# Attention phase: logits moved one step earlier, the two scratch PSUM banks reassigned, scratch work issued before the context matmul

A Trainium2 kernel in raw Bass, reviewed for correctness before it was run.

## The reference

~~~python
import numpy as np
import jax
import jax.numpy as jnp
def _softmax(x, axis=-1):
    return jax.nn.softmax(x, axis=axis)
def _gelu(x):
    return jax.nn.gelu(x, approximate=True)
def _silu(x):
    return jax.nn.silu(x)
def _sigmoid(x):
    return jax.nn.sigmoid(x)
def _layernorm(x, axis=-1, eps=1e-05):
    m = jnp.mean(x, axis=axis, keepdims=True)
    v = jnp.var(x, axis=axis, keepdims=True)
    return (x - m) / jnp.sqrt(v + eps)
def _scatter_add(tgt, idx, src, axis=0):
    return tgt.at[idx].add(src)
def _segment_sum(src, seg, n):
    return jax.ops.segment_sum(src, seg, n)
kernel_name = 'mk_adaln_ffn_d1_seqx_r4_c89a0a'
def setup_inputs(seed: int=0):
    np.random.seed(seed)
    _w = jnp.asarray
    def _rec_inputs():
        import jax
        import jax.numpy as jnp
        _rk = jax.random.key(seed)
        x = 7.22e-05 + 1 * jax.random.normal(jax.random.fold_in(_rk, 1), (16, 256, 512), jnp.float32)
        _lenS = 256 - jax.random.randint(jax.random.fold_in(_rk, 7), (16,), 0, max(1, 256 // 4) + 1, jnp.int32)
        _lenS2 = 256 - jax.random.randint(jax.random.fold_in(_rk, 8), (16,), 0, max(1, 256 // 4) + 1, jnp.int32)
        cond_2048 = jax.random.bernoulli(jax.random.fold_in(_rk, 11), 0.5063, (16, 512)).astype(jnp.float32)
        return (x, cond_2048)
    x, cond_2048 = _rec_inputs()
    def _L0_cond_setup():
        import jax, jax.numpy as jnp
        import numpy as np
        NH = 8
        NEG = -1e+30
        key = jax.random.key(seed)
        k1, k2, k3, k4 = jax.random.split(key, 4)
        B, D, T = (4, 256, 512)
        x = jax.random.normal(k1, (B, D, T), dtype=jnp.float32)
        mask = jax.random.randint(k2, (B, T), 0, 2).astype(jnp.float32)
        lim = float(np.sqrt(6.0 / (D + D)))
        Wq = jax.random.uniform(k3, (D, D), dtype=jnp.float32, minval=-lim, maxval=lim)
        Wo = jax.random.uniform(k4, (D, D), dtype=jnp.float32, minval=-lim, maxval=lim)
        return {'x': x, 'mask': mask, 'Wq': Wq, 'Wo': Wo}
    _L0_cond_all = _L0_cond_setup()
    _L0_cond_in = {k: v for k, v in _L0_cond_all.items() if k in ('Wq', 'Wo')}
    del _L0_cond_all
    def _L0_ffn_setup():
        import jax, jax.numpy as jnp
        import numpy as np
        B, S, D, I, E, K = (4, 256, 512, 256, 8, 2)
        key = jax.random.key(seed)
        ks = jax.random.split(key, 7)
        def w(k, shape, fan_in):
            return jax.random.normal(k, shape, dtype=jnp.float32) * fan_in ** (-0.5)
        return {'hidden_states': jax.random.normal(ks[0], (B, S, D), dtype=jnp.float32), 'router_w': w(ks[1], (D, E), D), 'gate_up_w': w(ks[2], (E, D, 2 * I), D), 'down_w': w(ks[3], (E, I, D), I), 'shared_gate_w': w(ks[4], (D, I), D), 'shared_up_w': w(ks[5], (D, I), D), 'shared_down_w': w(ks[6], (I, D), I)}
    _L0_ffn_all = _L0_ffn_setup()
    _L0_ffn_in = {k: v for k, v in _L0_ffn_all.items() if k in ('router_w', 'gate_up_w', 'down_w', 'shared_gate_w', 'shared_up_w', 'shared_down_w')}
    del _L0_ffn_all
    return {'x': x, 'cond_2048': cond_2048, 'L0_cond_Wq': _L0_cond_in['Wq'], 'L0_cond_Wo': _L0_cond_in['Wo'], 'L0_ffn_router_w': _L0_ffn_in['router_w'], 'L0_ffn_gate_up_w': _L0_ffn_in['gate_up_w'], 'L0_ffn_down_w': _L0_ffn_in['down_w'], 'L0_ffn_shared_gate_w': _L0_ffn_in['shared_gate_w'], 'L0_ffn_shared_up_w': _L0_ffn_in['shared_up_w'], 'L0_ffn_shared_down_w': _L0_ffn_in['shared_down_w']}
def reference(x, cond_2048, L0_cond_Wq, L0_cond_Wo, L0_ffn_router_w, L0_ffn_gate_up_w, L0_ffn_down_w, L0_ffn_shared_gate_w, L0_ffn_shared_up_w, L0_ffn_shared_down_w):
    import jax
    import jax.numpy as jnp
    def _L0_cond_ref(x, mask, Wq, Wo):
        import jax, jax.numpy as jnp
        import numpy as np
        NH = 8
        NEG = -1e+30
        B, D, T = x.shape
        dk = D // NH
        scale = 1.0 / jnp.sqrt(jnp.asarray(dk, x.dtype))
        xt = jnp.transpose(x, (0, 2, 1))
        q = xt @ Wq.T
        qh = q.reshape(B, T, NH, dk).transpose(0, 2, 1, 3)
        scores = scale * jnp.einsum('bhqd,bhkd->bhqk', qh, qh)
        cmask = mask[:, None, None, :]
        rmask = mask[:, None, :, None]
        logits = (scores * cmask + (1.0 - cmask) * NEG) * rmask
        attn = jax.nn.softmax(logits, axis=-1)
        ctx = jnp.einsum('bhqk,bhkd->bhqd', attn, qh)
        ctx = ctx.transpose(0, 2, 1, 3).reshape(B, T, D)
        out = ctx @ Wo.T
        return jnp.transpose(out, (0, 2, 1))
    def _L0_ffn_ref(hidden_states, router_w, gate_up_w, down_w, shared_gate_w, shared_up_w, shared_down_w):
        import jax, jax.numpy as jnp
        import numpy as np
        B, S, D, I, E, K = (4, 256, 512, 256, 8, 2)
        Bb, Ss, Dd = hidden_states.shape
        x = hidden_states.reshape(-1, Dd)
        T = x.shape[0]
        shared = jax.nn.silu(x @ shared_gate_w) * (x @ shared_up_w) @ shared_down_w
        logits = x @ router_w
        top_val, top_idx = jax.lax.top_k(logits, K)
        probs = jnp.zeros_like(logits).at[jnp.arange(T)[:, None], top_idx].set(jax.nn.sigmoid(top_val))
        xin = probs.T[:, :, None] * x[None]
        gu = jnp.einsum('etd,edf->etf', xin, gate_up_w)
        gate, up = jnp.split(gu, 2, axis=-1)
        h = jax.nn.silu(gate) * up
        expert_out = jnp.einsum('eti,eid->etd', h, down_w)
        combined = shared + expert_out.sum(axis=0)
        return combined.reshape(Bb, Ss, Dd)
    x = x + _L0_ffn_ref(_L0_cond_ref(x, cond_2048, L0_cond_Wq, L0_cond_Wo), L0_ffn_router_w, L0_ffn_gate_up_w, L0_ffn_down_w, L0_ffn_shared_gate_w, L0_ffn_shared_up_w, L0_ffn_shared_down_w)
    return x
_drawn_inputs = setup_inputs
def setup_inputs(seed=0):
    import zlib
    import numpy as np
    out = dict(_drawn_inputs(seed))
    spreads = {}
    factors = {}
    for name, (base, spread) in spreads.items():
        noise = np.random.default_rng([zlib.crc32(name.encode()), seed]).standard_normal(out[name].shape)
        drawn = base * np.exp(spread * noise) if base else spread * noise
        out[name] = jnp.asarray(drawn.astype(out[name].dtype))
    for name, factor in factors.items():
        out[name] = (out[name] * factor).astype(out[name].dtype)
    return out
~~~

## The kernel before

This version passed the check below.

Parts that the change does not touch are left out, as marked.

~~~python
from contextlib import ExitStack
import numpy as np
import concourse.bass as bass
from concourse import mybir
ALU = mybir.AluOpType
ACT = mybir.ActivationFunctionType
AX = mybir.AxisListType
F32 = mybir.dt.float32
F32R = mybir.dt.float32r
I32 = mybir.dt.int32
P = 128
BANK = 512
DK = 32
NEG = -1e30
LOWEST = -3.0e38
FIRST, MIDDLE, LAST = range(3)
MISC = [("k1_0", 0, 0), ("q1_0", 1, 1), ("k1_1", 2, 0), ("prev_ctx1_1", 3, 1), ("q1_1", 4, 0), ("max0_1", 4, 1), ("next_q0", 5, 0),
        ("prev_normed1", 6, 1), ("prev_hid0", 6, 0), ("prev_hid1", 7, 1), ("k1_2", 9, 1),
        ("q1_2", 10, 0), ("prev_hidT0", 10, 1), ("ctx0_0", 11, 0), ("k1_3", 12, 1), ("max1_0", 12, 0),
        ("q1_3", 13, 1), ("prev_hidT1", 14, 0),
        ("k0_0", 16, 0), ("q0_0", 17, 1), ("k0_1", 18, 0), ("ctx0_1", 19, 1), ("q0_1", 20, 0), ("max1_1", 20, 1),
        ("normed0", 22, 1), ("prev_router", 22, 0), ("next_q1", 23, 0), ("k0_2", 25, 1), ("q0_2", 26, 0),
        ("ctx1_0", 27, 0), ("k0_3", 28, 1), ("next_max0_0", 28, 0), ("q0_3", 29, 1)]
MISC_SETUP = [("wqT", 0), ("woT", 1), ("maskT", 0), ("q0", 0)]     + [(f"s0{c}_{h}", i) for h in range(4) for i, c in enumerate("kq")] + [("q1", 0), ("max0", 1)]
MISC_TAIL = [("tail_ctx1", 0), ("tail_normed", 1), ("tail_hid0", 0), ("tail_hid1", 1), ("tail_hidT0", 1),
             ("tail_hidT1", 0), ("tail_router", 1)]
BANK_OF = dict([(m[0], m[-1]) for m in MISC + MISC_SETUP + MISC_TAIL])
def misc_list(kind):
    return [m for m in MISC
            if not (kind == FIRST and m[0].startswith("prev"))
            and not (kind == LAST and (m[0].startswith("next") or m[0][:2] in ("k0", "q0")))]
def in_bank(uses, name):
    return [m[0] for m in uses if m[-1] == BANK_OF[name]]
def misc_count(b, kind, name):
    before = len(in_bank(MISC_SETUP, name))
    if kind != FIRST:
        before = before + len(in_bank(misc_list(FIRST), name)) + len(in_bank(misc_list(MIDDLE), name)) * (b - 1)
    return before + in_bank(misc_list(kind), name).index(name)
def setup_count(name):
    return in_bank(MISC_SETUP, name).index(name)
def tail_count(rows, name):
    return len(in_bank(MISC_SETUP, name)) + len(in_bank(misc_list(FIRST), name)) + len(in_bank(misc_list(LAST), name)) \
        + len(in_bank(misc_list(MIDDLE), name)) * (rows - 2) + in_bank(MISC_TAIL, name).index(name)
def fp32r(value):
    return float((np.float32(value).view(np.uint32) & np.uint32(0xFFFFF000)).view(np.float32))
def build(nc, x, cond, wq, wo, router_w, gate_up_w, down_w, sh_gate_w, sh_up_w, sh_down_w, out, stop_after=9):
    B, D, T = x.shape
    E, _, F2 = gate_up_w.shape
    I = F2 // 2
    KD = D // P
    KT = T // P
    NQ = T // P
    G = D // P
    TOKENS = B * D
    TT = TOKENS // P
    SCALE = float(DK) ** -0.5
    assert T == BANK and KD == G == 2
    ctx = ExitStack()
    with ctx:
        def sb(name, shape, dt=F32):
            return ctx.enter_context(nc.sbuf_tensor(name, shape, dt))
        def sem(name):
            return ctx.enter_context(nc.semaphore(name))
        bank = [ctx.enter_context(nc.psum_tensor(f"bank{i}", [P, BANK], F32)) for i in range(8)]
        hidden = nc.dram_tensor("hidden_dram", [TOKENS, T], F32)
# ... lines 66 to 72 left out
        def sb(name, shape, dt=F32):
            return attention.enter_context(nc.sbuf_tensor(name, shape, dt))
        HPU = 4
        NJ = HPU * NQ
        BIAS_ROWS = 5
        MASK_ONE = 2.0 ** 50
        MASK_NEG = fp32r(NEG / SCALE / BIAS_ROWS / MASK_ONE)
        R_MASK, R_MAX = 3 * DK, 3 * DK + BIAS_ROWS
        K_MAX, K_ALL = R_MAX, R_MAX + 2
# ... lines 82 to 96 left out
        vals = [sb(f"vals{g}", [P, NQ, HPU, 2 * DK]) for g in range(G)]
        row_max = [sb(f"row_max{g}", [P, NJ]) for g in range(G)]
        max_hi = sb("max_hi", [2 * NQ, P], F32R)
        max_lo = sb("max_lo", [2 * NQ, P], F32R)
# ... lines 101 to 116 left out
        emptied = [sem(f"misc_emptied{i}") for i in range(2)]
        vals_ready = sem("vals_ready")
        cols_cleared = sem("cols_cleared")
        mask_copied = sem("mask_copied")
        cols_ready = sem("cols_ready")
        qm_ready = sem("qm_ready")
        hi_ready = sem("hi_ready")
        logits_written = sem("logits_written")
        logits_reduced = sem("logits_reduced")
        max_hi_ready = sem("max_hi_ready")
        keys_written = sem("keys_written")
        probs_ready = sem("probs_ready")
        weighed = sem("weighed")
        ctx_copied = sem("ctx_copied")
        inv_ready = sem("inv_ready")
        hidden_stored = sem("hidden_stored")
        pool_waits_passed = sem("pool_waits_passed")
        sp_waits_passed = sem("sp_waits_passed")
        block = attention.enter_context(nc.Block())
        def rows(eng, body):
            body(0, FIRST)
            with eng.Fori(1, B - 1) as b:
                body(b, MIDDLE)
            body(B - 1, LAST)
        def is_int(n, m):
            return isinstance(n, int) and n == m
        def tail(name):
            return tail_count(B, name)
        def four(m):
            return m[:, :].rearrange("p (k c) -> p k c", c=P)
        @block.sync
        def _(sp):
            def load_max(b, g, two, name, count):
                i = BANK_OF[name]
                sp.wait_ge(emptied[i], count + 1)
                for i, part in enumerate((max_hi, max_lo)):
                    dst = q_stack[g][R_MAX + i:R_MAX + i + 1, 2 * two:2 * two + 2, :]
                    sp.dma_start(dst.bitcast(F32).rearrange("o h (q p) -> o (h q) p", p=P), part[:, :].bitcast(F32))\
                        .then_inc(max_loaded[g], 16)
            def store_hidden(b, copied):
                for i in range(2):
                    sp.wait_ge(emptied[i], copied[i])
                    sp.sem_inc(sp_waits_passed, 1)
                sp.dma_start(hidden[bass.ds(b * D, D), :].rearrange("(k p) t -> p k t", p=P), hid[:, :, :])\
                    .then_inc(hidden_stored, 16)
            sp.sem_inc(hidden_stored, 16)
            sp.dma_start(w_nat[:, 0, :, :], wq.rearrange("(m p) d -> p m d", p=P)).then_inc(weights_loaded[0], 16)
            sp.dma_start(x_row[:, :, :], x[0].rearrange("(k p) t -> p k t", p=P)).then_inc(x_loaded, 16)
            sp.dma_start(mask_nat[:, :], cond.rearrange("b (q p) -> (b q) p", p=P)).then_inc(mask_loaded, 16)
            sp.dma_start(w_nat[:, 1, :, :], wo.rearrange("(m p) d -> p m d", p=P)).then_inc(weights_loaded[1], 16)
            sp.dma_start(router_sb[:, :, :], router_w.rearrange("(k p) e -> p k e", p=P)).then_inc(router_loaded, 16)
            load_max(0, 0, 0, "max0", setup_count("max0"))
            for dst, src in zip(shared_in, (sh_gate_w, sh_up_w)):
                sp.dma_start(dst[:, :, :], src.rearrange("(k p) i -> p k i", p=P)).then_inc(shared_loaded, 16)
            sp.dma_start(shared_out[:, :, :], sh_down_w.rearrange("(k p) d -> p k d", p=P)).then_inc(shared_loaded, 16)
            def body(b, kind):
                if kind != LAST:
                    sp.wait_ge(qm_ready, 2 * b + 2)
                    sp.sem_inc(sp_waits_passed, 1)
                    sp.dma_start(x_row[:, :, :], x[bass.ds(b + 1, 1)].rearrange("o (k p) t -> p (o k) t", p=P))\
                        .then_inc(x_loaded, 16)
                load_max(b, 0, 1, "max0_1", misc_count(b, kind, "max0_1"))
                if kind != FIRST:
                    store_hidden(b - 1, [misc_count(b, kind, f"prev_hid{i}") + 1 for i in range(2)])
                load_max(b, 1, 0, "max1_0", misc_count(b, kind, "max1_0"))
                load_max(b, 1, 1, "max1_1", misc_count(b, kind, "max1_1"))
                if kind != LAST:
                    load_max(b + 1, 0, 0, "next_max0_0", misc_count(b, kind, "next_max0_0"))
            rows(sp, body)
            store_hidden(B - 1, [tail(f"tail_hid{i}") + 1 for i in range(2)])
            sp.wait_ge(hidden_stored, 16 * B + 16)
        @block.gpsimd
        def _(pool):
# ... lines 190 to 193 left out
            def split(b, g, name, copied):
# ... lines 195 to 199 left out
                pool.wait_ge(mask_copied, u + 1)
                pool.wait_ge(emptied[BANK_OF[name]], copied)
                nc.gpsimd.tensor_tensor(qm[:, :, :], q_nat[:, :, :],
                                        mask_now[:, :].unsqueeze(2).broadcast_to([P, NQ, P]), ALU.mult)\
                    .then_inc(qm_ready, 1)
                m = mask_now[:, :].unsqueeze(2).unsqueeze(3).broadcast_to([P, NQ, HPU, BIAS_ROWS])
                nc.gpsimd.tensor_scalar(q_cols[g][:, :, :, R_MASK:R_MAX], m, MASK_ONE, None, ALU.mult)\
                    .then_inc(cols_ready, 1)
                nc.gpsimd.tensor_scalar(k_cols[g][:, :, :, R_MASK:R_MAX], m, -MASK_NEG, MASK_NEG, ALU.mult, ALU.add)\
# ... lines 209 to 211 left out
                for cols, at in ((q_cols[g], DK), (k_cols[g], 2 * DK)):
                    nc.gpsimd.tensor_tensor(cols[:, :, :, at:at + DK], whole, q_cols[g][:, :, :, 0:DK], ALU.subtract)\
                        .then_inc(cols_ready, 1)
            def values(u, g, steps_before):
                if steps_before is not None:
                    pool.wait_ge(weighed, steps_before)
                    pool.sem_inc(pool_waits_passed, 1)
                nc.gpsimd.tensor_copy(vals[g][:, :, :, 0:DK], q_nat[:, :, :].rearrange("p k (h d) -> p k h d", h=HPU))\
                    .then_inc(vals_ready, 1)
            pool.wait_ge(cols_cleared, 4)
            pool.wait_ge(emptied[BANK_OF["maskT"]], setup_count("maskT") + 1)
            split(0, 0, "q0", setup_count("q0") + 1)
            values(0, 0, None)
            split(0, 1, "q1", setup_count("q1") + 1)
            def body(b, kind):
                values(2 * b + 1, 1, None if kind == FIRST else 2 * NJ * b)
                if kind != LAST:
                    split(b + 1, 0, "next_q0", misc_count(b, kind, "next_q0") + 1)
                    values(2 * b + 2, 0, 2 * NJ * b + NJ)
                    split(b + 1, 1, "next_q1", misc_count(b, kind, "next_q1") + 1)
            rows(pool, body)
        @block.tensor
        def _(pe):
# ... lines 235 to 257 left out
            def turn_normed(m, name, count):
                pe.wait_ge(emptied[BANK_OF[name]], count)
                return turn_blocks(m, lambda k: ctx_nat[:, k, :, :].rearrange("p h d -> p (h d)"), NQ)
            def hidden_half(m, e, copied):
                pe.wait_ge(emptied[BANK_OF["prev_normed1"]], copied)
                for g in range(G):
                    last = nc.tensor.matmul(m[:, :], woT[:, g, e * P:(e + 1) * P], ctxn[:, g, :],
                                            start=(g == 0), stop=(g == G - 1))
                return last
            def turn_hidden(m, e, copied):
                pe.wait_ge(emptied[BANK_OF[f"prev_hid{e}"]], copied)
                return turn_blocks(m, lambda k: hid[:, e, k * P:(k + 1) * P], KT)
            def route(m, copied):
                for e in range(KD):
                    pe.wait_ge(emptied[BANK_OF[f"prev_hidT{e}"]], copied[e])
                    for k in range(KT):
                        last = nc.tensor.matmul(m[:, e * E:(e + 1) * E], hidT[:, e, k, :], router_sb[:, k, :],
                                                start=(k == 0), stop=(k == KT - 1))
                return last
            def use(name, count, f, *args):
                i = BANK_OF[name]
                if not is_int(count, 0):
                    pe.wait_ge(emptied[i], count)
                f(misc[i], *args).then_inc(written[i], 1)
            def use_misc(b, kind, slot):
                for name, s, _ in misc_list(kind):
                    if s != slot:
                        continue
                    c = misc_count(b, kind, name)
                    u = 2 * b
                    done = lambda n: misc_count(b, kind, n) + 1
                    job = {
                        "prev_ctx1_1": (turn_ctx, u - 1, 1), "ctx0_0": (turn_ctx, u, 0),
                        "ctx0_1": (turn_ctx, u, 1), "ctx1_0": (turn_ctx, u + 1, 0),
                        "max0_1": (turn_max, u, 0, 1), "max1_0": (turn_max, u + 1, 1, 0),
                        "max1_1": (turn_max, u + 1, 1, 1), "next_max0_0": (turn_max, u + 2, 0, 0),
                        "prev_normed1": (turn_normed, "prev_ctx1_1", "prev_ctx1_1"), "normed0": (turn_normed, "ctx0_1", "ctx0_1"),
                        "next_q0": (project_q, b + 1, 0), "next_q1": (project_q, b + 1, 1)}
                    if name[1] in "01" and name[0] in "qk":
                        h, g = int(name[-1]), int(name[1])
                        j = (turn_cols, u + 1 if g else u + 2, (q_cols if name[0] == "q" else k_cols)[g], h)
                    elif name.startswith("prev_hid") or name == "prev_router":
                        if name == "prev_router":
                            j = (route, [done("prev_hidT0"), done("prev_hidT1")])
                        elif "T" in name:
                            j = (turn_hidden, int(name[-1]), done(f"prev_hid{name[-1]}"))
                        else:
                            j = (hidden_half, int(name[-1]), done("prev_normed1"))
                    else:
                        j = job[name]
                        if j[0] is turn_normed:
                            j = (turn_normed, j[1], done(j[2]))
                    use(name, c, *j)
            def find_logits(u, g, two, i):
                n = 4 * NQ * u + 2 * NQ * two + i
                h, q = 2 * two + i // NQ, i % NQ
                if not (isinstance(n, int) and n < 2):
                    pe.wait_ge(logits_reduced, n - 1)
                nc.tensor.matmul(logit_bank[i % 2][:, :], q_stack[g][0:K_MAX, h, q * P:(q + 1) * P],
                                 k_stack[g][0:K_MAX, h, :], start=True, stop=True).then_inc(logits_written, 1)
            def stack_ready(name, count):
                pe.wait_ge(emptied[BANK_OF[name]], count + 1)
            def head_and_block(j):
                two, k, h = j // (2 * NQ), (j // 2) % NQ, j % 2
                return two, k, 2 * two + h, h
            def find_keys(b, g, j):
                n = NJ * (2 * b + g) + j
                two, k, h, _ = head_and_block(j)
                if j == 2:
                    pe.wait_ge(vals_ready, 2 * b + g + 1)
                if j % (2 * NQ) == 0:
                    pe.wait_ge(max_loaded[g], 64 * b + 32 * (two + 1))
                if not (isinstance(n, int) and n < 2):
                    pe.wait_ge(probs_ready, n - 1)
                nc.tensor.matmul(key_bank[j % 2][:, :], k_stack[g][0:K_ALL, h, k * P:(k + 1) * P],
                                 q_stack[g][0:K_ALL, h, :], start=True, stop=True).then_inc(keys_written, 1)
            def weigh(u, g, j):
                n = NJ * u + j
                two, k, h, half = head_and_block(j)
                pe.wait_ge(probs_ready, n + 1)
                if k == 0 and half == 0:
                    if not (isinstance(u, int) and 2 * u + two < 2):
                        pe.wait_ge(ctx_copied, 2 * u + two - 1)
                nc.tensor.matmul(ctx_bank[two][half * 64:half * 64 + 64, :], vals[g][:, k, h, :],
                                 probsT[j % 4][:, :], start=(k == 0), stop=(k == NQ - 1)).then_inc(weighed, 1)
            pe.wait_ge(ident_ready, 1)
            for i, name in enumerate(("wqT", "woT")):
                pe.wait_ge(weights_loaded[i], 16)
                last = None
                for k in range(KD):
                    for m in range(KD):
                        c = k * D + m * P
                        last = turn(misc[BANK_OF[name]][:, c:c + P], w_nat[:, i, m, k * P:(k + 1) * P])
                last.then_inc(written[BANK_OF[name]], 1)
            pe.wait_ge(mask_loaded, 16)
            use("maskT", setup_count("maskT"), lambda m: turn(m[:, 0:B * NQ], mask_nat[:, :], B * NQ))
            pe.wait_ge(emptied[BANK_OF["wqT"]], 1)
            use("q0", setup_count("q0"), project_q, 0, 0)
            for name, _ in MISC_SETUP:
                if name.startswith("s0"):
                    use(name, setup_count(name), turn_cols, 0, (q_cols if name[2] == "q" else k_cols)[0], int(name[-1]))
                if name == "q1":
                    use(name, setup_count(name), project_q, 0, 1)
            for name, _ in MISC_SETUP:
                if name.startswith("s0"):
                    stack_ready(name, setup_count(name))
            for i in range(2 * NQ):
                find_logits(0, 0, 0, i)
            use("max0", setup_count("max0"), turn_max, 0, 0, 0)
            pe.wait_ge(router_loaded, 16)
            pe.wait_ge(ones_ready, G)
            pe.wait_ge(emptied[BANK_OF["woT"]], setup_count("woT") + 1)
            def body(b, kind):
                for s in range(2 * NJ):
                    g, j = divmod(s, NJ)
                    u = 2 * b + g
                    last_unit = kind == LAST and g == 1
                    if j in (0, 2) and (kind != FIRST or g == 1):
                        h = 2 + j // 2
                        if g == 1:
                            for c in "kq":
                                stack_ready(f"{c}1_{h}", misc_count(b, kind, f"{c}1_{h}"))
                    if j in (8, 10) and not last_unit:
                        h = (j - 8) // 2
                        for c in "kq":
                            name = f"{c}1_{h}" if g == 0 else f"{c}0_{h}"
                            stack_ready(name, misc_count(b, kind, name))
                    def logits(i):
                        if j % 8 < NQ:
                            if j < 8:
                                find_logits(u, g, 1, 2 * j + i)
                            elif not last_unit:
                                find_logits(u + 1, 1 - g, 0, 2 * (j - 8) + i)
                    logits(0)
                    find_keys(b, g, j)
                    logits(1)
                    if kind != FIRST or s >= 2:
                        if j >= 2:
                            weigh(u, g, j - 2)
                        else:
                            weigh(u - 1, 1 - g, j - 2 + NJ)
                    use_misc(b, kind, s)
            rows(pe, body)
            u = 2 * B - 1
            for j in (NJ - 2, NJ - 1):
                weigh(u, 1, j)
            use("tail_ctx1", tail("tail_ctx1"), turn_ctx, u, 1)
            use("tail_normed", tail("tail_normed"), turn_normed, "tail_ctx1", tail("tail_ctx1") + 1)
            for e in range(2):
                use(f"tail_hid{e}", tail(f"tail_hid{e}"), hidden_half, e, tail("tail_normed") + 1)
            for e in range(2):
                use(f"tail_hidT{e}", tail(f"tail_hidT{e}"), turn_hidden, e, tail(f"tail_hid{e}") + 1)
            use("tail_router", tail("tail_router"), route, [tail(f"tail_hidT{e}") + 1 for e in range(2)])
        @block.scalar
        def _(act):
            def empty(name, count, dst, view=lambda m: m[:, :]):
                i = BANK_OF[name]
                act.wait_ge(written[i], count + 1)
                nc.scalar.activation(dst, view(misc[i]), ACT.Copy).then_inc(emptied[i], 1)
            def empty_q(name, count, u):
                if not is_int(u, 0):
                    act.wait_ge(qm_ready, u)
                    act.wait_ge(vals_ready, u)
                empty(name, count, q_nat[:, :, :], four)
            def upper(u, g):
                act.wait_ge(qm_ready, u + 1)
                whole = qm[:, :, :].rearrange("p k (h d) -> p k h d", h=HPU)
                for cols, at in ((q_cols[g], 0), (q_cols[g], 2 * DK), (k_cols[g], 0), (k_cols[g], DK)):
                    nc.scalar.activation(cols[:, :, :, at:at + DK].bitcast(F32R), whole, ACT.Copy)\
                        .then_inc(hi_ready, 1)
            def empty_stack(name, count, stack, h):
                empty(name, count, stack[:, h, :])
            def upper_max(name, count, n):
                i = BANK_OF[name]
                act.wait_ge(written[i], count + 1)
                if not is_int(n, 0):
# ... lines 434 to 439 left out
            def exp(n, j):
                act.wait_ge(keys_written, n + 1)
                if not (isinstance(n, int) and n < 4):
                    act.wait_ge(weighed, n - 3)
                nc.scalar.activation(probsT[j % 4][:, :], key_bank[j % 2][:, :], ACT.Exp, scale=SCALE)\
                    .then_inc(probs_ready, 1)
            def copy_ctx(u, two):
                act.wait_ge(weighed, NJ * u + 2 * NQ * (two + 1))
                nc.scalar.activation(ctx_raw[two][:, :], ctx_bank[two][:, :], ACT.Copy).then_inc(ctx_copied, 1)
            def empty_misc(b, kind, slot):
                for name, s, _ in misc_list(kind):
                    if s != slot:
                        continue
                    c = misc_count(b, kind, name)
                    if name in ("next_q0", "next_q1"):
                        empty_q(name, c, 2 * b + 2 + int(name[-1]))
                    elif name[0] == "k":
                        empty_stack(name, c, k_stack[int(name[1])], int(name[-1]))
                    elif name == "prev_normed1":
                        empty(name, c, ctxn[:, 1, :])
                    elif name == "normed0":
                        empty(name, c, ctxn[:, 0, :])
                    elif name == "prev_hid0":
                        act.wait_ge(hidden_stored, 16 * b)
                        empty(name, c, hid[:, 0, :])
                    elif name == "prev_hidT0":
                        empty(name, c, hidT[:, 0, :, :], four)
                    elif name == "max0_1":
                        upper_max(name, c, (b, 0, 0))
                    elif name == "max1_0":
                        upper_max(name, c, (b, 0, 1))
                    elif name == "max1_1":
                        upper_max(name, c, (b, 1, 0))
                    elif name == "next_max0_0":
                        upper_max(name, c, (b, 1, 1))
            empty("wqT", 0, wqT[:, :, :], lambda m: m[:, :].rearrange("p (k c) -> p k c", k=KD))
# ... lines 476 to 485 left out
            def body(b, kind):
                for s in range(2 * NJ):
                    g, j = divmod(s, NJ)
                    exp(NJ * (2 * b + g) + j, j)
                    if j == 1 and (kind != FIRST or g == 1):
                        copy_ctx(2 * b + g - 1, 1)
                    if j == 2 * NQ + 1:
                        copy_ctx(2 * b + g, 0)
                    empty_misc(b, kind, s)
                    if j == 7 and kind != LAST:
                        upper(2 * b + 2 + g, g)
            rows(act, body)
            copy_ctx(2 * B - 1, 1)
            empty("tail_normed", tail("tail_normed"), ctxn[:, 1, :])
            act.wait_ge(hidden_stored, 16 * B)
            empty("tail_hid0", tail("tail_hid0"), hid[:, 0, :])
            empty("tail_hidT0", tail("tail_hidT0"), hidT[:, 0, :, :], four)
        @block.vector
        def _(dve):
            def empty(name, count, dst, view=lambda m: m[:, :]):
                i = BANK_OF[name]
                dve.wait_ge(written[i], count + 1)
                nc.vector.tensor_copy(dst, view(misc[i])).then_inc(emptied[i], 1)
            def reduce(u, g, two, i):
                dve.wait_ge(logits_written, 4 * NQ * u + 2 * NQ * two + i + 1)
                c = 2 * NQ * two + i
                nc.vector.tensor_reduce(row_max[g][:, c:c + 1], logit_bank[i % 2][:, :], AX.X, ALU.max)\
                    .then_inc(logits_reduced, 1)
            def lower_max(name, count, n):
                i = BANK_OF[name]
                dve.wait_ge(max_hi_ready, n + 1)
                nc.vector.scalar_tensor_tensor(out=max_lo[:, :], in0=misc[i][0:2 * NQ, 0:P], scalar=-1.0,
                                               in1=max_hi[:, :].bitcast(F32), op0=ALU.mult, op1=ALU.subtract)\
                    .then_inc(emptied[i], 1)
            def normalise(name, count, u, two):
                i = BANK_OF[name]
                n = 2 * u + two
                v = misc[i][:, :].rearrange("p (k h c) -> p k h c", k=NQ, h=2)
# ... lines 524 to 529 left out
            def empty_misc(b, kind, slot):
                for name, s, _ in misc_list(kind):
                    if s != slot:
                        continue
                    c = misc_count(b, kind, name)
                    if name[0] == "q":
                        empty(name, c, q_stack[int(name[1])][:, int(name[-1]), :])
                    elif name == "prev_hid1":
                        dve.wait_ge(hidden_stored, 16 * b)
                        empty(name, c, hid[:, 1, :])
                    elif name == "prev_hidT1":
                        empty(name, c, hidT[:, 1, :, :], four)
                    elif name == "prev_router":
                        empty(name, c, logits_all[:, bass.ds((b - 1) * KD, KD), :],
                              lambda m: m[:, 0:KD * E].rearrange("p (k e) -> p k e", k=KD))
                    elif name == "max0_1":
                        lower_max(name, c, 4 * b + 1)
                    elif name == "max1_0":
                        lower_max(name, c, 4 * b + 2)
                    elif name == "max1_1":
                        lower_max(name, c, 4 * b + 3)
                    elif name == "next_max0_0":
                        lower_max(name, c, 4 * b + 4)
                    elif name == "prev_ctx1_1":
                        normalise(name, c, 2 * b - 1, 1)
                    elif name == "ctx0_0":
                        normalise(name, c, 2 * b, 0)
                    elif name == "ctx0_1":
                        normalise(name, c, 2 * b, 1)
                    elif name == "ctx1_0":
                        normalise(name, c, 2 * b + 1, 0)
            for g in range(G):
                nc.vector.memset(k_cols[g][:, :, :, R_MAX:P], 1.0).then_inc(cols_cleared, 1)
                nc.vector.memset(q_cols[g][:, :, :, R_MAX:P], 0.0).then_inc(cols_cleared, 1)
                nc.vector.memset(vals[g][:, :, :, DK:2 * DK], 1.0).then_inc(ones_ready, 1)
            for name, _ in MISC_SETUP:
                if name.startswith("s0q"):
                    empty(name, setup_count(name), q_stack[0][:, int(name[-1]), :])
            for i in range(2 * NQ):
                reduce(0, 0, 0, i)
            lower_max("max0", setup_count("max0"), 0)
            def body(b, kind):
                for s in range(2 * NJ):
                    g, j = divmod(s, NJ)
                    u = 2 * b + g
                    for i in range(2):
                        if j < NQ:
                            reduce(u, g, 1, 2 * j + i)
                        if 8 <= j < 8 + NQ and not (kind == LAST and g == 1):
                            reduce(u + 1, 1 - g, 0, 2 * (j - 8) + i)
                    empty_misc(b, kind, s)
            rows(dve, body)
            normalise("tail_ctx1", tail("tail_ctx1"), 2 * B - 1, 1)
            dve.wait_ge(hidden_stored, 16 * B)
            empty("tail_hid1", tail("tail_hid1"), hid[:, 1, :])
            empty("tail_hidT1", tail("tail_hidT1"), hidT[:, 1, :, :], four)
            empty("tail_router", tail("tail_router"), logits_all[:, (B - 1) * KD:B * KD, :],
                  lambda m: m[:, 0:KD * E].rearrange("p (k e) -> p k e", k=KD))
        attention.close()
        NT = -(-(2 * TOKENS + E * (P - 1)) // (2 * P)) * 2
        KI = I // P
        def sb(name, shape, dt=F32):
            return ctx.enter_context(nc.sbuf_tensor(name, shape, dt))
        gate_up_sb = sb("gate_up_sb", [P, E * KT, F2])
        down_sb = sb("down_sb", [P, E * KI, T])
        experts_loaded = sem("experts_loaded")
        slot_token = sb("slot_token", [P, NT], I32)
        slot_prob = sb("slot_prob", [P, NT])
        tile_expert = sb("tile_expert", [1, NT], I32)
        token_slot = sb("token_slot", [P, 2, TT], I32)
        expert_rows = nc.dram_tensor("expert_rows_dram", [NT * P, T], F32)
        routing = ExitStack()
        ctx.enter_context(routing)
        with routing:
            def rb(name, shape, dt=F32):
                return routing.enter_context(nc.sbuf_tensor(name, shape, dt))
            AT_ONCE = 4
            expert_no = rb("expert_no", [P, TT, E])
            before_e = rb("before_e", [P, E, E])
            tile_no = rb("tile_no", [P, NT])
# ... lines 610 to 640 left out
            def rsem(name):
                return routing.enter_context(nc.semaphore(name))
# ... lines 643 to 690 left out
            def _(dve):
# ... lines 692 to 715 left out
                dve.wait_ge(sigm_ready, 1)
                link(v.tensor_scalar(sigm[:, :, :], sigm[:, :, :], 1.0, None, ALU.add))
                link(v.reciprocal(prob[:, :, :], sigm[:, :, :]))
                dve.wait_ge(counted, 1)
# ... lines 720 to 727 left out
                link(v.tensor_tensor(slots[:, :, :], spare[:, :, :],
                                     bank[0][:, 0:TT * E].rearrange("p (t e) -> p t e", e=E), ALU.add))
                link(v.tensor_scalar(rest[:, 0, :], inclusive[:, TT - 1, :], 1.0 / P, None, ALU.mult))
                link(v.tensor_tensor(over[:, :, :], rest[:, 0, :].unsqueeze(2).broadcast_to([P, E, TT]),
                                     tile_no[:, 0:TT].unsqueeze(1).broadcast_to([P, E, TT]), ALU.is_gt))
# ... lines 733 to 748 left out
                link(v.tensor_copy(slot_i[:, :, :], slot_f[:, :, :]))
                v.tensor_scalar(s_tile_i[:, :, :], slot_i[:, :, :], P.bit_length() - 1, None, ALU.logical_shift_right)
                link(v.tensor_scalar(s_place_i[:, :, :], slot_i[:, :, :], P - 1, None, ALU.bitwise_and))
                v.tensor_copy(s_tile[:, :, :], s_tile_i[:, :, :])
                link(v.tensor_copy(s_place[:, :, :], s_place_i[:, :, :]))
                for n in range(2 * TT):
                    c, t = divmod(n, TT)
                    if n >= AT_ONCE:
                        dve.wait_ge(pair_added, n - AT_ONCE + 1)
                    v.tensor_scalar(at_place[n % AT_ONCE][:, :], place_no[:, :], s_place[:, c, t:t + 1], None, ALU.is_equal)
                    v.tensor_scalar(at_tile[n % AT_ONCE][:, 0, :], tile_no[:, :], s_tile[:, c, t:t + 1],
                                    token_no[:, t:t + 1], ALU.is_equal, ALU.mult)
# ... lines 761 to 767 left out
        with experts:
            def eb(name, shape, dt=F32):
                return [experts.enter_context(nc.sbuf_tensor(f"{name}{i}", shape, dt)) for i in range(2)]
            def esem(name):
                return experts.enter_context(nc.semaphore(name))
# ... lines 773 to 944 left out
        with shared:
            def fb(name, shape, dt=F32):
                return [shared.enter_context(nc.sbuf_tensor(f"{name}{i}", shape, dt)) for i in range(2)]
            def fsem(name):
                return shared.enter_context(nc.semaphore(name))
# ... lines 950 to 1134 left out
_INS = ["x", "cond_2048", "L0_cond_Wq", "L0_cond_Wo", "L0_ffn_router_w", "L0_ffn_gate_up_w", "L0_ffn_down_w",
        "L0_ffn_shared_gate_w", "L0_ffn_shared_up_w", "L0_ffn_shared_down_w"]
def kernel(**inputs):
# ... lines 1138 to 1142 left out
    for name in _INS:
        a = np.ascontiguousarray(inputs[name])
        arrays[f"in_{name}"] = a
        args.append(nc.dram_tensor(f"in_{name}", a.shape, mybir.dt.from_np(a.dtype), kind="ExternalInput").ap())
    shape = inputs["x"].shape
    args.append(nc.dram_tensor("out_0", shape, F32, kind="ExternalOutput").ap())
# ... lines 1149 to 1152 left out
~~~

## The change

The change evens out the software pipeline of the attention phase. The last row-max logits of each half are found one step sooner: `logits_at` puts them in steps 7 to 10, 15 and 0 to 2, with two more in the setup. The max transposes can then follow in steps 3, 11, 19 and 27. Uses of the two scratch PSUM banks are dealt out again to suit, the stack waits shrink to one per bank, and scratch work goes ahead of `weigh` in each step.

~~~diff
--- before.py
+++ after.py
@@ -13,18 +13,18 @@
 DK = 32
 NEG = -1e30
 LOWEST = -3.0e38
 FIRST, MIDDLE, LAST = range(3)
-MISC = [("k1_0", 0, 0), ("q1_0", 1, 1), ("k1_1", 2, 0), ("prev_ctx1_1", 3, 1), ("q1_1", 4, 0), ("max0_1", 4, 1), ("next_q0", 5, 0),
-        ("prev_normed1", 6, 1), ("prev_hid0", 6, 0), ("prev_hid1", 7, 1), ("k1_2", 9, 1),
-        ("q1_2", 10, 0), ("prev_hidT0", 10, 1), ("ctx0_0", 11, 0), ("k1_3", 12, 1), ("max1_0", 12, 0),
-        ("q1_3", 13, 1), ("prev_hidT1", 14, 0),
-        ("k0_0", 16, 0), ("q0_0", 17, 1), ("k0_1", 18, 0), ("ctx0_1", 19, 1), ("q0_1", 20, 0), ("max1_1", 20, 1),
-        ("normed0", 22, 1), ("prev_router", 22, 0), ("next_q1", 23, 0), ("k0_2", 25, 1), ("q0_2", 26, 0),
-        ("ctx1_0", 27, 0), ("k0_3", 28, 1), ("next_max0_0", 28, 0), ("q0_3", 29, 1)]
+MISC = [("k1_0", 0, 0), ("q1_0", 1, 1), ("k1_1", 2, 0), ("max0_1", 3, 1), ("q1_1", 4, 0), ("prev_ctx1_1", 4, 1),
+        ("next_q0", 5, 0), ("prev_normed1", 6, 1), ("prev_hid0", 7, 0), ("prev_hid1", 8, 1), ("k1_2", 9, 0),
+        ("q1_2", 10, 1), ("prev_hidT0", 10, 0), ("max1_0", 11, 1), ("k1_3", 12, 0), ("ctx0_0", 12, 1),
+        ("q1_3", 13, 0), ("prev_hidT1", 14, 1),
+        ("k0_0", 16, 0), ("q0_0", 17, 1), ("k0_1", 18, 0), ("max1_1", 19, 1), ("q0_1", 20, 0), ("ctx0_1", 20, 1),
+        ("prev_router", 22, 0), ("normed0", 22, 1), ("next_q1", 23, 0), ("k0_2", 25, 1), ("q0_2", 26, 0),
+        ("next_max0_0", 27, 1), ("k0_3", 28, 0), ("ctx1_0", 28, 1), ("q0_3", 29, 0)]
 MISC_SETUP = [("wqT", 0), ("woT", 1), ("maskT", 0), ("q0", 0)]     + [(f"s0{c}_{h}", i) for h in range(4) for i, c in enumerate("kq")] + [("q1", 0), ("max0", 1)]
-MISC_TAIL = [("tail_ctx1", 0), ("tail_normed", 1), ("tail_hid0", 0), ("tail_hid1", 1), ("tail_hidT0", 1),
-             ("tail_hidT1", 0), ("tail_router", 1)]
+MISC_TAIL = [("tail_ctx1", 0), ("tail_normed", 1), ("tail_hid0", 0), ("tail_hid1", 1), ("tail_hidT0", 0),
+             ("tail_hidT1", 1), ("tail_router", 0)]
 BANK_OF = dict([(m[0], m[-1]) for m in MISC + MISC_SETUP + MISC_TAIL])
 def misc_list(kind):
     return [m for m in MISC
             if not (kind == FIRST and m[0].startswith("prev"))
@@ -143,8 +143,16 @@
         def tail(name):
             return tail_count(B, name)
         def four(m):
             return m[:, :].rearrange("p (k c) -> p k c", c=P)
+        def logits_at(j):
+            if j < 3:
+                return 0, 1, 2 * j + 2
+            if 7 <= j < 11:
+                return 1, 0, 2 * (j - 7)
+            if j == NJ - 1:
+                return 1, 1, 0
+            return None
         @block.sync
         def _(sp):
             def load_max(b, g, two, name, count):
                 i = BANK_OF[name]
@@ -363,41 +371,36 @@
                     stack_ready(name, setup_count(name))
             for i in range(2 * NQ):
                 find_logits(0, 0, 0, i)
             use("max0", setup_count("max0"), turn_max, 0, 0, 0)
+            for i in range(2):
+                find_logits(0, 0, 1, i)
             pe.wait_ge(router_loaded, 16)
             pe.wait_ge(ones_ready, G)
             pe.wait_ge(emptied[BANK_OF["woT"]], setup_count("woT") + 1)
             def body(b, kind):
                 for s in range(2 * NJ):
                     g, j = divmod(s, NJ)
                     u = 2 * b + g
                     last_unit = kind == LAST and g == 1
-                    if j in (0, 2) and (kind != FIRST or g == 1):
-                        h = 2 + j // 2
-                        if g == 1:
-                            for c in "kq":
-                                stack_ready(f"{c}1_{h}", misc_count(b, kind, f"{c}1_{h}"))
-                    if j in (8, 10) and not last_unit:
-                        h = (j - 8) // 2
-                        for c in "kq":
-                            name = f"{c}1_{h}" if g == 0 else f"{c}0_{h}"
+                    if j in (7, NJ - 1) and not last_unit:
+                        stacks = [f"{c}{1 - g}_{h}" for h in ((0, 1) if j == 7 else (2, 3)) for c in "kq"]
+                        for name in {BANK_OF[m]: m for m in stacks}.values():
                             stack_ready(name, misc_count(b, kind, name))
                     def logits(i):
-                        if j % 8 < NQ:
-                            if j < 8:
-                                find_logits(u, g, 1, 2 * j + i)
-                            elif not last_unit:
-                                find_logits(u + 1, 1 - g, 0, 2 * (j - 8) + i)
+                        found = logits_at(j)
+                        if found and not (last_unit and found[0]):
+                            du, two, n = found
+                            find_logits(u + du, g ^ du, two, n + i)
                     logits(0)
                     find_keys(b, g, j)
                     logits(1)
+                    use_misc(b, kind, s)
                     if kind != FIRST or s >= 2:
                         if j >= 2:
                             weigh(u, g, j - 2)
                         else:
                             weigh(u - 1, 1 - g, j - 2 + NJ)
-                    use_misc(b, kind, s)
             rows(pe, body)
             u = 2 * B - 1
             for j in (NJ - 2, NJ - 1):
                 weigh(u, 1, j)
@@ -567,17 +570,18 @@
                     empty(name, setup_count(name), q_stack[0][:, int(name[-1]), :])
             for i in range(2 * NQ):
                 reduce(0, 0, 0, i)
             lower_max("max0", setup_count("max0"), 0)
+            for i in range(2):
+                reduce(0, 0, 1, i)
             def body(b, kind):
                 for s in range(2 * NJ):
                     g, j = divmod(s, NJ)
                     u = 2 * b + g
-                    for i in range(2):
-                        if j < NQ:
-                            reduce(u, g, 1, 2 * j + i)
-                        if 8 <= j < 8 + NQ and not (kind == LAST and g == 1):
-                            reduce(u + 1, 1 - g, 0, 2 * (j - 8) + i)
+                    found = logits_at(j)
+                    if found and not (kind == LAST and g == 1 and found[0]):
+                        for i in range(2):
+                            reduce(u + found[0], g ^ found[0], found[1], found[2] + i)
                     empty_misc(b, kind, s)
             rows(dve, body)
             normalise("tail_ctx1", tail("tail_ctx1"), 2 * B - 1, 1)
             dve.wait_ge(hidden_stored, 16 * B)
~~~

## The check

The check is the build for the chip, then a run in the instruction-level simulator with its race detector on. The run must end, and the outputs must be finite and agree with the reference within bounds. The ways it can end:

A. it passes
B. a data race: two accesses to the same memory (SBUF, PSUM or DRAM) that nothing orders, a PSUM bank conflict among them
C. a semaphore race: a wait that different increments can meet, or an increment or clear that is not ordered with a wait and can change what the wait sees
D. deadlock or hang: instructions wait on each other for ever, whether the build finds the cycle, the simulator stops, or the run times out
E. NaN or inf turns up in an output or on the way
F. wrong values: finite, but they differ from the reference by more than the check allows
G. a read of memory that was never written or still holds another tile's data, or an access out of bounds
H. the build refuses the kernel: no space, an operand or instruction that the hardware rules do not allow, or a check of the builder such as low-precision accumulation
I. the chip stops the program with an error

## The review, before the run

**Logit order (PE against DVE).** With `NQ` = 4, `find_logits` numbers its work 16u + 8·two + i.
- Setup now makes 0..9. Row 0 makes 10..15 in j = 0..2, the next unit's first eight in j = 7..10, and its 8 and 9 in j = 15. The sequence has no gap.
- DVE walks the same `logits_at`, with the same exclusion for the last unit. `logits_reduced >= n - 1` still protects the two-bank ring.
- `turn_max` uses come one step after the last reduce: 3 after 2, 11 after 10, 19 after 18, 27 after 26.

**Stack waits.** `{BANK_OF[m]: m for m in stacks}` keeps the last name per bank, and each list is in issue order.
- Step 7: `q1_1` (bank 0) and `q1_0` (bank 1).
- Step 15: `q1_3` and `q1_2`.
- Step 23: `q0_1` and `q0_0`.
- Step 31: `q0_3` and `k0_2`.
- All are issued at least two steps before the wait, and they cover both heads. Setup waits for all eight stacks, so logits 8 and 9 are safe.

**Scratch bank counts.** The list is sorted by step, so the count order equals PE issue order.
- Bank 0 has 14, 17 and 9 uses in FIRST, MIDDLE and LAST; bank 1 has 12, 16 and 13.
- Each use waits for the previous emptying and each emptying for its own write. The ACT and DVE increments of `emptied[i]` are therefore serial, and no wait can be met by the wrong one.

**Names tied to banks.**
- `store_hidden` assumes hid0 in bank 0 and hid1 in bank 1, which still holds.
- `route` uses the banks of `prev_hidT0/1`, now 0 and 1. `MISC_TAIL` was changed to match.
- `hidden_half` uses bank 1 for both normed names.

**Deadlock from `use_misc` before `weigh`.** The risky steps are those where ACT waits in `copy_ctx` for that step's own `weigh`: s = 1, 9, 17, 25.
- The uses there are `q1_0`, `k1_2`, `q0_0`, `k0_2`. Their bank predecessors are `ctx1_0` (28), `prev_hid0` (7), `prev_hidT1` (14), `normed0` (22), all emptied earlier.
- `exp` needs only `weighed >= n - 3`, two PE steps back.
- Pool's `values` waits for the `weigh` in steps 1 and 17. The uses in those steps need `split`, which precedes `values`.
- `upper` in step 7 needs `next_q0`, emptied in step 5.
- SP order (max0_1, hidden store, max1_0, max1_1, next max) matches steps 3, 7/8, 11, 19, 27.

**Reuse in flight.**
- `ctx_raw` is turned at 4, 12, 20, 28 and next rewritten after a later `weigh`.
- Stack heads are rewritten only after the old unit's `find_keys`, in PE order.
- Max DMAs touch rows 101 and 102, outside the `0:K_MAX` that the logits read. `max_hi` still waits for the previous DMA.
- `row_max` columns are rewritten only after a logit that PE issued later than the old `turn_max`.
- `ctx_nat` is rewritten only after a transpose later than `turn_normed`.

**Tail.** Bank 0 runs ctx1, hid0, hidT0, router; bank 1 runs normed, hid1, hidT1. PE, ACT and DVE visit them in that order. `tail_normed` sits in bank 1, so its own wait also covers `ctx1_0`.

**Least trust: `normalise("tail_ctx1", ...)`.** `ctx1_0` moved to bank 1 while `tail_ctx1` stayed in bank 0. In LAST nothing follows `ctx1_0` in bank 1, so PE issues `tail_ctx1` without having waited for its emptying.

If the unseen reciprocal buffer is one tile for both halves, DVE overwrites it with only its own program order after the previous multiply's read. Before, the shared bank 0 ordered them. This is a same-engine write after read, which in-order execution should satisfy. A strict detector could object, or the buffer may be per half.

**Numerics, shapes, initialisation.** The arithmetic, the operands and the PSUM accumulation groups are unchanged. No new buffer appears.

Chances: A 70, B 14, C 3, D 6, E 1, F 3, G 1, H 1, I 1.

Forecast: A

## The result

The version passed the check.

## An earlier try

An earlier version of this change deadlocked:

~~~text
DeadlockException: Deadlock detected!
simulate(): machine quiescent with 22 timeline(s) still parked — deadlock:
  core 0 I-1806: parked on DeviceAcquire { device: Engine { engine: PE, component: WAIT_STAGE }, role: OTHER, parts: DeviceParts { mask: 65535, mode: 0 } }
  core 0 I-1806: parked on SemWait { wait: SyncWait { sync_type: semaphore, id: 114, ant_name: Some("misc_emptied1"), wait_mode: sem_ge_imm, wait_value: Some(272), wait_reg: None }, receive_overhead_ns: 29 }
  core 0 I-1807: parked on DeviceAcquire { device: Engine { engine: PE, component: WAIT_STAGE }, role: OTHER, parts: DeviceParts { mask: 65535, mode: 0 } }
  core 0 I-1808: parked on DeviceAcquire { device: Engine { engine: PE, component: WAIT_STAGE }, role: OTHER, parts: DeviceParts { mask: 65535, mode: 0 } }
  core 0 I-1809: parked on DeviceAcquire { device: Engine { engine: PE, component: WAIT_STAGE }, role: OTHER, parts: DeviceParts { mask: 65535, mode: 0 } }
  core 0 I-2936: parked on SemWait { wait: SyncWait { sync_type: semaphore, id: 112, ant_name: Some("misc_written1"), wait_mode: sem_ge_imm, wait_value: Some(259), wait_reg: None }, receive_overhead_ns: 7 }
[cut]
~~~

From that version to this one:

~~~diff
--- before.py
+++ after.py
@@ -16,20 +16,20 @@
 FIRST, MIDDLE, LAST = range(3)
 MISC = [("k1_0", 0, 0), ("q1_0", 1, 1), ("k1_1", 2, 0), ("max0_1", 3, 1), ("q1_1", 4, 0), ("prev_ctx1_1", 4, 1),
         ("next_q0", 5, 0), ("prev_normed1", 6, 1), ("prev_hid0", 7, 0), ("prev_hid1", 8, 1), ("k1_2", 9, 0),
         ("q1_2", 10, 1), ("prev_hidT0", 10, 0), ("max1_0", 11, 1), ("k1_3", 12, 0), ("ctx0_0", 12, 1),
         ("q1_3", 13, 0), ("prev_hidT1", 14, 1),
         ("k0_0", 16, 0), ("q0_0", 17, 1), ("k0_1", 18, 0), ("max1_1", 19, 1), ("q0_1", 20, 0), ("ctx0_1", 20, 1),
         ("prev_router", 22, 0), ("normed0", 22, 1), ("next_q1", 23, 0), ("k0_2", 25, 1), ("q0_2", 26, 0),
         ("next_max0_0", 27, 1), ("k0_3", 28, 0), ("ctx1_0", 28, 1), ("q0_3", 29, 0)]
 MISC_SETUP = [("wqT", 0), ("woT", 1), ("maskT", 0), ("q0", 0)]     + [(f"s0{c}_{h}", i) for h in range(4) for i, c in enumerate("kq")] + [("q1", 0), ("max0", 1)]
-MISC_TAIL = [("tail_ctx1", 0), ("tail_normed", 1), ("tail_hid0", 0), ("tail_hid1", 1), ("tail_hidT0", 1),
-             ("tail_hidT1", 0), ("tail_router", 1)]
+MISC_TAIL = [("tail_ctx1", 0), ("tail_normed", 1), ("tail_hid0", 0), ("tail_hid1", 1), ("tail_hidT0", 0),
+             ("tail_hidT1", 1), ("tail_router", 0)]
 BANK_OF = dict([(m[0], m[-1]) for m in MISC + MISC_SETUP + MISC_TAIL])
 def misc_list(kind):
     return [m for m in MISC
             if not (kind == FIRST and m[0].startswith("prev"))
             and not (kind == LAST and (m[0].startswith("next") or m[0][:2] in ("k0", "q0")))]
 def in_bank(uses, name):
     return [m[0] for m in uses if m[-1] == BANK_OF[name]]
 def misc_count(b, kind, name):
     before = len(in_bank(MISC_SETUP, name))
@@ -377,22 +377,21 @@
             pe.wait_ge(router_loaded, 16)
             pe.wait_ge(ones_ready, G)
             pe.wait_ge(emptied[BANK_OF["woT"]], setup_count("woT") + 1)
             def body(b, kind):
                 for s in range(2 * NJ):
                     g, j = divmod(s, NJ)
                     u = 2 * b + g
                     last_unit = kind == LAST and g == 1
                     if j in (7, NJ - 1) and not last_unit:
-                        for h in (0, 1) if j == 7 else (2, 3):
-                            for c in "kq":
-                                name = f"{c}{1 - g}_{h}"
-                                stack_ready(name, misc_count(b, kind, name))
+                        stacks = [f"{c}{1 - g}_{h}" for h in ((0, 1) if j == 7 else (2, 3)) for c in "kq"]
+                        for name in {BANK_OF[m]: m for m in stacks}.values():
+                            stack_ready(name, misc_count(b, kind, name))
                     def logits(i):
                         found = logits_at(j)
                         if found and not (last_unit and found[0]):
                             du, two, n = found
                             find_logits(u + du, g ^ du, two, n + i)
                     logits(0)
                     find_keys(b, g, j)
                     logits(1)
                     use_misc(b, kind, s)
~~~

## Which parts matter

Each of these was run through the same check:

- the change without its part at lines 17 to 26 (from `MISC = [("k1_0", 0, 0), ("q1_0", 1, 1), ("k1_1", 2, 0), ("prev_ctx1_1"`) of the kernel before: passed the check
- the change without its part at lines 367 to 390 (from `pe.wait_ge(router_loaded, 16)`) of the kernel before: passed the check

## Why

**The tail counts decide it.** `route` takes its bank from one name and its count from another. The bank comes from `pe.wait_ge(emptied[BANK_OF[f"prev_hidT{e}"]], copied[e])`, and in the tail the count is `tail(f"tail_hidT{e}") + 1`. The pair is right only if `tail_hidT0` and `prev_hidT0` share a bank, and the two `hidT1` names as well.

With B = 16, bank 0 has 8 setup uses, then 14 + 14·17 + 9, which makes 269 before the tail. Bank 1 has 6 + 12 + 14·16 + 13 = 255.

In the version that passed:
- Bank 0 runs ctx1 269, hid0 270, hidT0 271, router 272. Bank 1 runs normed 255, hid1 256, hidT1 257.
- `route` waits for `emptied[0]` to reach 272 and `emptied[1]` to reach 258. ACT's emptying of `tail_hidT0` and DVE's of `tail_hidT1` give exactly those values.

**The earlier try had the new `MISC` with the old `MISC_TAIL`.**
- Bank 0 ended with `tail_hidT1` at 271. Bank 1 ran normed 255, hid1 256, hidT0 257, router 258.
- For e = 1, `route` then took bank 1 from `prev_hidT1` and 271 + 1 from the tail. That is the parked `misc_emptied1` wait with `wait_value: Some(272)`.
- In code order PE waits inside `route`, after the router matmuls for e = 0 and ahead of those for e = 1. DVE's last instruction of the attention block, `empty("tail_router", ...)`, waits for `misc_written1` at 259, which the last of those matmuls would raise.
- Even DVE's own increment would bring `emptied[1]` only to 259. The wait of 272 could never be met.
- For e = 0 the same slip gave a wait of 258 on bank 0, which already stood above it. The router use's own wait for `emptied[1]` at 258 still covered `hidT0`.

**The other table entries keep such pairs.** `hidden_half` uses the bank of `prev_normed1`, and `tail_normed` is in bank 1 too. `turn_hidden` uses the banks of `prev_hid0` and `prev_hid1`, which match `tail_hid0` and `tail_hid1`. `turn_normed` looks up bank and count from one name.

**The table is not needed for correctness.** The run without lines 17 to 26 restored both old tables together and passed under the new logit steps.

**Logits.** PE and DVE number the same sequence, so a shift in steps moves no count. The run without lines 367 to 390 put PE's logits and stack waits back while DVE kept the new steps, and it passed. DVE then asks one step before PE delivers, and `logits_written` holds it. That part must include the two setup logits; otherwise PE would issue 8 and 9 twice.

**Stack waits.** One wait per bank is enough because every use of a bank waits for the emptying before it, and each list names the later use last. The earlier try waited for every stack, and the tail arithmetic alone explains its hang.

**`use_misc` before `weigh`.** In steps 1, 9, 17 and 25 ACT waits in `copy_ctx` for that step's `weigh`. The bank predecessors of the uses there are emptied in earlier steps, so PE reaches `weigh`. Had one been emptied by ACT after that `copy_ctx`, PE and ACT would have waited on each other (not run).

**Not settled.** Moving `use_misc` was not run alone. The scratch buffer in `normalise` stands in lines left out; the race detector accepted it, for a reason not visible here.

## On a chip

A simulator pass does not show the kernel on silicon. The Trainium skill's "VectorE: DVE Perf Modes" page says that program order does not make a read after a write safe between consecutive VectorE instructions, so what orders the instructions inside `normalise` matters on a chip. Part of `normalise` is left out, and nothing shown is a chip run.

## The review in hindsight

The forecast was right. The deciding step was the remark that `route` uses the banks of `prev_hidT0/1` and that "`MISC_TAIL` was changed to match", with the tail order traced bank by bank. The earlier try failed at precisely that pair.

There is a real flaw of emphasis. The review gave the pair one line without numbers, though it had already counted 14, 17 and 9 uses in bank 0 and 12, 16 and 13 in bank 1. Carrying those, with the setup's 8 and 6 uses, to 269 and 255 would have shown the waits to be met at 272 and 258, and shown how one swapped bank makes a wait unreachable.

Least trust went to `normalise("tail_ctx1", ...)`, which the race detector accepted. Letter B got 14 and D only 6, although an edit to a table of waits can fail as a hang, as the earlier try did.

## What to carry to other kernels

When a table deals uses out to banks and the waits take their counts from it, list every wait that takes the bank from one name and the count from another, and check that both names share a bank. Carry the counts to the end of the kernel, prologue and tail included: a swapped bank can leave one wait unreachable and another already met. A shift of matching work between steps on two engines moves no count where both number the same sequence and wait on those numbers; the run with PE's logits and stack waits put back passed. Whether the new order closes a cycle of waits is still to be checked.
